# A change to a kernel

A Trainium2 kernel in raw Bass. Each change is traced through the code before it is run; then its result is given, and at the end why.

## The inputs

The reference program's inputs, by name, type and shape:

~~~text
L0_attn_src: float32 [4, 1024, 128]
L0_attn_ln1_g: float32 [128]
L0_attn_ln1_b: float32 [128]
L0_attn_ln2_g: float32 [128]
L0_attn_ln2_b: float32 [128]
L0_attn_W1: float32 [128, 512]
L0_attn_b1: float32 [512]
L0_attn_W2: float32 [512, 128]
L0_attn_b2: float32 [128]
L0_ffn_gate_w: float32 [8, 128]
L0_ffn_w1: float32 [8, 512, 128]
L0_ffn_b1: float32 [8, 512]
L0_ffn_w2: float32 [8, 128, 512]
L0_ffn_b2: float32 [8, 128]
L0_ffn_sw1: float32 [512, 128]
L0_ffn_sb1: float32 [512]
L0_ffn_sw2: float32 [128, 512]
L0_ffn_sb2: float32 [128]
L0_c: float32 [4, 128]
L0_wmod: float32 [128, 768]
~~~

## The kernel

This version passes the check below. Parts that the changes do not touch are left out, as marked.

~~~python
from contextlib import ExitStack
import concourse.bass as bass
from concourse import mybir
F32 = mybir.dt.float32
F16 = mybir.dt.float16
U8 = mybir.dt.uint8
BF16 = mybir.dt.bfloat16
I32 = mybir.dt.int32
ALU = mybir.AluOpType
ACT = mybir.ActivationFunctionType
AX = mybir.AxisListType
P = 128
D = 128
F = 512
B = 4
S = 1024
NT = 32
NU = 8
# ... lines 19 to 25 stand in the diff
NTL = 2 * NT * P // TOKS + 7
SHARED = NX - 1
# ... lines 28 to 42 left out
def steps(at, period=8, count=NU, late=None, later=0):
    out = {}
    for u in range(count):
# ... lines 46 to 52 stand in the diff
FF_1, FF_1B = steps(17, late="ff_1"), steps(19, late="ff_1b")
FF_R, FF_RB = steps(18, late="ff_r"), steps(20, late="ff_rb")
FF_2 = steps(21, late="ff_2")
LN3_A, LN3_N, LN3_B = steps(23, late="ln3_a"), steps(25, late="ln3_n"), steps(26, late="ln3_b")
LN4_A, LN4_N, LN4_B = steps(27, late="ln4_a"), steps(29, late="ln4_n"), steps(30, late="ln4_b")
PAYLOAD, H2_T = steps(32, late="payload"), steps(34, late="h2_T")
GATE, ROUTE_A, ROUTE_X = steps(35, late="gate"), steps(36, late="route_a"), steps(37, late="route_x")
# ... lines 60 to 68 left out
def adaln_block_kernel(nc, src, c_t, wmod, ln1_g, ln1_b, ln2_g, ln2_b, aw1, ab1, aw2, ab2,
                       gate_t, w1_t, b1_t, w2_t, b2_r, out):
    ctx = ExitStack()
    with ctx:
        def sb(name, shape, dt=F32, stack=ctx):
            return stack.enter_context(nc.sbuf_tensor(name, shape, dt))
        def sem(name):
            return ctx.enter_context(nc.semaphore(name))
        V, A, T, G, Y = nc.vector, nc.scalar, nc.tensor, nc.gpsimd, nc.sync
        X = sb("X", [P, NT, D])
        H = sb("H", [P, NT, D])
        MOD = sb("MOD", [P, B, 7, D])
        SA, CA1, GA, SB, CB1, GB, BA = range(7)
        rows = sb("rows", [P, 4, D])
# ... lines 83 to 95 left out
        ones2 = sb("ones2", [P, P], F16)
        nidx = sb("nidx", [2, 1])
# ... lines 98 to 110 stand in the diff
        mhalf = sb("mhalf", [P, 4])
        nmean = sb("nmean", [P, NSC, 4])
        PAY = sb("PAY", [P, 2, 4, 2, ROW], I32)
        RT = sb("RT", [P, 2, 4, 5, 8])
# ... lines 115 to 123 left out
        codes = sb("codes", [P, 8])
        eoff = sb("eoff", [P, 8])
        lower = sb("lower", [P, P], BF16)
        onesb = sb("onesb", [P, P], BF16)
        xh = sb("xh", [P, F], F16)
# ... lines 129 to 132 left out
        ps = [ctx.enter_context(nc.psum_tensor(f"ps{i}", [P, 512], F32)) for i in range(8)]
        SM, ST, VO = ps[0:2], ps[2:4], ps[4]
# ... lines 135 to 141 left out
        wm = sb("wm", [P, 768], F32, misc0)
        b2row = sb("b2row", [2, NX + 1, D], F32, misc0)
# ... lines 144 to 162 stand in the diff
        i32f = sb("i32f", [P, 16])
        nti = sb("nti", [P, 8])
        tri = sb("tri", [1, 8, 8])
# ... lines 166 to 183 left out
        g32 = sb("g32", [P, NG, 4 * TOKS])
        gh = sb("gh", [P, NG, 4 * TOKS], F16)
# ... lines 186 to 199 stand in the diff
        d_xt = [sem(f"d_xt{i}") for i in range(NR)]
        d_xm = [sem(f"d_xm{i}") for i in range(NM)]
        d_y = [sem(f"d_y{i}") for i in range(NY)]
# ... lines 203 to 218 stand in the diff
        v_scaled = [sem(f"v_scaled{i}") for i in range(4)]
        v_shifted = [sem(f"v_shifted{i}") for i in range(4)]
        s_pool = sem("s_pool")
        p_split, p_xb, p_att, p_rest, p_tok = (
            sem(f"p_{n}") for n in "split xb att rest tok".split())
        p_rstd = [sem(f"p_rstd{i}") for i in range(4)]
        p_shifted = [sem(f"p_shifted{i}") for i in range(4)]
# ... lines 226 to 230 left out
        def unit(t, u):
            return t[:, 4 * u:4 * u + 4, :]
# ... lines 233 to 241 left out
        def bank(*use):
            return MISC[bank_of[use][0]]
        def full(*use):
            i, before = bank_of[use]
            return m_full[i], before + 1
        def freed(*use):
            i, before = bank_of[use]
# ... lines 249 to 256 stand in the diff
        w2f = w2c[:].rearrange("p e j h d -> p (e j h d)").bitcast(U8)
        b2f = b2s[:].rearrange("p e d -> p (e d)").bitcast(U8)
        b1f = b1c[:].rearrange("p e j -> p (e j)")
        def turned(u):
            return unit(H, u).rearrange("p t d -> p (t d)").bitcast(F16).rearrange("p (h n) -> p h n", h=2)
# ... lines 262 to 265 left out
        def tensor_program():
# ... lines 267 to 274 left out
            def take(*use):
                ring.append(ring.pop(0))
# ... lines 277 to 355 stand in the diff
                    t = T.transpose(bk[:, 128 * j:128 * j + 128], view[:, j, :], ident[:])
                fill(t, name, u)
            def layer1(name, u, j, w1, xhi, xlo):
                bk = take(name, u, j)
                cs = slice(128 * j, 128 * j + 128)
# ... lines 361 to 363 left out
            def layer2(name, u, rh, rl, w2, brow):
                bk = take(name, u)
# ... lines 366 to 375 left out
            def modulate(b):
                for hlf in range(2):
                    bk = take("mod", b, hlf)
# ... lines 379 to 385 left out
            def first_layer(q, xhi, xlo, weights):
                for half in range(2):
                    bk = hold(4 + 2 * (q % 2) + half, ("first", q, half))
# ... lines 389 to 395 left out
            def second_layer(q, weights, bias):
                bk = take("second", q)
# ... lines 398 to 427 left out
            def expert_second(q):
                e = T.snap(columns.pop(q - NSH) * 2)
                second_layer(q, lambda j: [w2f[:, 4 * D * j + 2 * D * hl:][:, bass.ds(e, 2 * D)].bitcast(F16)
                                           for hl in range(2)], b2f[:, bass.ds(e >> 3, 2 * D)].bitcast(F16))
            for k in range(FIRST, LAST + 1):
                if k == ALIAS:
                    ring.insert(0, 3)
                if 0 <= k < 64:
# ... lines 436 to 444 stand in the diff
                        T.wait_ge(c_made, MADE["gt"])
                    T.wait_ge(*freed("h2T", u))
                    for t in range(4):
                        o = bk[:, 8 * t:8 * t + 8]
# ... lines 449 to 452 left out
                    fill(t, "gate", u)
                if k == -20:
# ... lines 455 to 468 stand in the diff
                    T.wait_ge(p_shifted[0], u + 1)
                    transposed("hT", u, unit(H, u))
                for u in X1_T.get(k, ()):
                    if norm_on_scalar(u):
                        T.wait_ge(p_shifted[1], u + 1)
                    else:
                        T.wait_ge(v_shifted[1], u - NU + 3)
# ... lines 476 to 495 left out
                for u in H2_T.get(k, ()):
                    bk = take("h2T", u).bitcast(F16)
# ... lines 498 to 502 left out
                for u in ROUTE_P.get(k, ()):
                    s = u % 2
                    bk = take("rank", u)
# ... lines 506 to 517 left out
                if k == COUNTS:
                    bk = take("counts")
                    T.wait_ge(v_car, NU + 1)
                    fill(T.matmul(bk[:, 0:8], onesb[:], CARB[:], start=True, stop=True), "counts")
                for t in ATT_A.get(k, ()):
                    bk = take("att", t)
# ... lines 524 to 534 left out
        def scalar_program():
# ... lines 536 to 580 left out
            for k in range(FIRST, LAST + 1):
                if k == ALIAS:
                    A.wait_ge(p_att, NT)
                if 0 <= k < 64:
                    for hf in range(2):
                        A.wait_ge(s_st, 2 * k + hf + 1)
                        A.activation(PT[:, k % 2, hf, :], ST[hf][:], ACT.Exp).then_inc(a_exp, 1)
                if 1 <= k <= 64:
# ... lines 589 to 596 stand in the diff
                    A.activation(pieces[n][1], staged(n), ACT.Copy).then_inc(a_split, 1)
                if k == -21:
# ... lines 599 to 628 stand in the diff
                    for j in range(2):
# ... lines 630 to 633 left out
                for u in H2_T.get(k, ()):
                    A.wait_ge(*full("h2T", u))
# ... lines 636 to 657 left out
                for u in ROUTE_X.get(k, ()):
                    ex = RT[:, u % 2, :, 0, :]
# ... lines 660 to 668 left out
        def vector_program():
            count = 0
            def did(ins):
                nonlocal count
                count += 1
                ins.then_inc(s_dve, 1)
                return count
# ... lines 676 to 698 left out
            def rest(u, j):
# ... lines 700 to 710 left out
            def tile_send(q):
# ... lines 712 to 723 left out
                else:
# ... lines 725 to 727 left out
                    V.tensor_tensor(ysb[:, i % NY], y, XM[:, i, :, 0:1].bitcast(F32).broadcast_to([P, 2, D]),
                                    ALU.mult).then_inc(frees("second", q), 1)
            normed = {}
            wide = [P, 4, 8]
# ... lines 732 to 747 stand in the diff
                        V.wait_ge(d_max, 16 * n)
                    V.tensor_copy(nmT[:], bank("nm", n)[0:32, 0:64].bitcast(F16)).then_inc(frees("nm", n), 1)
                for u in LN1_D.get(k, ()):
                    low("hT", u, hTh[:, u % 2, :], hTl[:, u % 2, :])
# ... lines 752 to 768 left out
                for u in ROUTE_A.get(k, ()):
                    s = u % 2
                    ex, lg = RT[:, s, :, 0, :], RT[:, s, :, 4, :]
                    V.wait_ge(*full("gate", u))
                    V.tensor_copy(lg, bank("gate", u)[:, 0:32].rearrange("p (t e) -> p t e", e=8)).then_inc(
                        frees("gate", u), 1)
# ... lines 775 to 777 left out
                for u in ROUTE_C.get(k, ()):
# ... lines 779 to 786 left out
                    V.wait_ge(s_dve, did(V.tensor_reduce(SLF[:, s], OO[:, s], AX.X, ALU.add)))
# ... lines 788 to 790 left out
                    V.wait_ge(s_dve, did(V.tensor_reduce(gs8[:, s], MB[:, s].rearrange("p t e -> p e t"), AX.X, ALU.add)))
# ... lines 792 to 804 stand in the diff
                    V.wait_ge(c_made, MADE["iota"])
                    V.wait_ge(c_made, MADE["tri"])
                    V.tensor_copy(cnt[:], bank("counts")[:, 0:8]).then_inc(frees("counts"), 1)
                    V.wait_ge(*freed("counts"))
                    V.wait_ge(s_dve, did(V.tensor_tensor(padf[:], cnt[0:1], base[0:1], ALU.add)))
# ... lines 810 to 824 left out
                    V.wait_ge(s_dve, did(V.tensor_tensor(eidf[:], eidf[:], oct8[:].unsqueeze(1).broadcast_to([1, NW, 8]),
                                                         ALU.mult)))
                    V.wait_ge(s_dve, did(V.tensor_reduce(word[:], eidf[:], AX.X, ALU.add)))
                    V.tensor_copy(EID[:], word[:]).then_inc(v_eid, 1)
                    V.wait_ge(s_dve, did(V.tensor_tensor(gj[:], ge[:], jump[:].unsqueeze(1).broadcast_to(tw), ALU.mult)))
                    V.wait_ge(s_dve, did(V.tensor_reduce(sums[:, 1], gj[:], AX.X, ALU.add)))
# ... lines 831 to 841 stand in the diff
                for u in LN1_B.get(k, ()):
                    b = u // 2
                    V.wait_ge(s_dve, mod_done[b])
                    scaled(0, u, unit(H, u), bc(MOD[:, b, CA1, :])).then_inc(v_scaled[0], 1)
# ... lines 846 to 869 left out
                for u in ROUTE_B.get(k, ()):
                    s = u % 2
                    ex, eq, p2 = (RT[:, s, :, n, :] for n in range(3))
# ... lines 873 to 905 left out
                for b in GATES.get(k, ()):
# ... lines 907 to 914 left out
                    V.tensor_tensor(MOD[:, b, GA, :], MOD[:, b, GA, :], rows[:, 2, :], ALU.mult).then_inc(v_gate, 1)
                    V.wait_ge(v_gate, b + 1)
                if k == -21:
                    V.wait_ge(a_sig, 1)
                    V.wait_ge(s_dve, did(V.tensor_scalar(sE[:], sE[:], 1.0, None, ALU.add)))
                    V.wait_ge(s_dve, did(V.reciprocal(sE[:], sE[:])))
# ... lines 921 to 935 stand in the diff
                for u in LN2_N.get(k, ()):
                    if not norm_on_scalar(u):
                        normalise(1, 8 + u, u, unit(H, u), unit(H, u))
                for u in LN3_N.get(k, ()):
                    if not norm_on_scalar(u):
                        normalise(2, u, u, unit(H, u), unit(H, u))
# ... lines 942 to 955 stand in the diff
                q = tile_of(k, "send")
                if q is not None:
                    tile_send(q)
            for u in range(NU):
# ... lines 960 to 964 left out
        def gpsimd_program():
            count = 0
            def did(ins):
                nonlocal count
                count += 1
                ins.then_inc(s_pool, 1)
                return count
            def select(tile, cond, fill, base_, pattern, cm):
                return G.affine_select(out=tile, in_=tile, compare_op=cond, fill=fill, base=base_, pattern=pattern,
                                       channel_multiplier=cm)
            def zeros_then(t, value=0.0):
                G.wait_ge(s_pool, did(G.memset(t, value)))
            def diag(t, base_=0):
                return select(t, ALU.not_equal, 1.0, base_, [[-1, t.shape[-1]]], 1)
# ... lines 979 to 986 left out
            def rest(u, j):
# ... lines 988 to 994 left out
            for k in range(FIRST, LAST + 1):
                if k == ALIAS:
                    G.wait_ge(p_att, NT)
                for u in FF_R.get(k, ()):
                    if u < 6:
                        rest(u, 1)
                for u in FF_RB.get(k, ()):
                    if u < 6:
                        rest(u, 3)
# ... lines 1004 to 1009 stand in the diff
                    rstd(0, u, u)
                for u in LN1_B.get(k, ()):
                    G.wait_ge(v_scaled[0], u + 1)
                    G.tensor_tensor(unit(H, u), unit(H, u), bc(MOD[:, u // 2, SA, :]), ALU.add).then_inc(p_shifted[0], 1)
                for u in RESIDUAL.get(k, ()):
                    G.wait_ge(v_gate, u // 2 + 1)
# ... lines 1016 to 1028 left out
                for t in range(4):
                    for u in DISPATCH[t].get(k, ()):
                        if t == 0:
                            G.wait_ge(v_slots, u + 1)
                            G.wait_ge(a_pay, u + 1)
# ... lines 1034 to 1036 left out
                                rows_d, bass.IndirectOffsetOnAxis(ap=SL[:, u % 2, c, t:t + 1], axis=0),
                                PAY[:, u % 2, t, c, :], None).then_inc(d_sent[u % 2], 16)
# ... lines 1039 to 1084 stand in the diff
                           channel_multiplier=4).then_inc(c_made, 1)
                    for e in range(8):
                        G.memset(codes[:, e:e + 1], float(8 - e))
                        z = G.memset(eoff[:, e:e + 1], float(e * CAP))
                    z.then_inc(c_made, 1)
                    G.wait_ge(d_small, 112)
# ... lines 1091 to 1103 left out
                for u in PAYLOAD.get(k, ()):
# ... lines 1105 to 1110 left out
                    half = PAY[:, u % 2].bitcast(F16)
# ... lines 1112 to 1119 left out
        def sync_program():
# ... lines 1121 to 1137 left out
            Y.dma_start(ab1c[:], ab1).then_inc(d_small, 16)
            Y.dma_start(b1c[:], b1_t.rearrange("p (e j) -> p e j", j=4)).then_inc(d_small, 16)
            for i, v in enumerate((ln1_g, ln1_b)):
                Y.dma_start(rows[:, i, :], v.rearrange("(a n) -> a n", a=1).broadcast_to([P, D])).then_inc(d_small, 16)
            for k in range(FIRST, LAST + 1):
                if k == ALIAS:
# ... lines 1144 to 1168 stand in the diff
                    Y.dma_start(staged(n), pieces[n][0]).then_inc(d_stg[n % NSTG], 16)
                if k == 69:
                    Y.wait_ge(c_made, MADE["padr"])
# ... lines 1172 to 1201 left out
def kernel(**inputs):
# ... lines 1203 to 1209 left out
    b2 = np.concatenate([i["L0_ffn_b2"], i["L0_ffn_sb2"][None]])
# ... lines 1211 to 1231 left out
~~~

## The check

Each version is built for the chip and then run in the instruction-level simulator with its race detector on. The run must end, and the outputs must be finite and agree with the reference within bounds. A version can fail by a data race, a semaphore race, a deadlock, NaN or inf, wrong values, a read of memory that it has not written, or a refusal by the build. The simulator fills memory that was never written with NaN and refuses most reads of bytes that still belong to an earlier tile. The race detector takes semaphore waits and drains, with what follows from them, as order. Queue order serves between TensorE's matmuls and transposes, except in the row-tile case below; on another engine it does not order a compute instruction's write after an earlier compute instruction's read, whatever the distance. It also counts as data races, when nothing orders them, two engines on one PSUM bank and 32-partition quadrant, reads included; two matmuls from different row tiles of one tiling mode into one bank and quadrant; and two Pool instructions in which different Q7 cores both read or both write the same 16 partitions, the cores being counted from each operand's start partition. A wait on an engine's compute instruction covers its earlier compute instructions. Most reads of SBUF or PSUM bytes last written under another tensor's name are refused, padding included.

## Change 1, to the kernel above

~~~diff
--- before.py
+++ after.py
@@ -19,7 +19,6 @@
 NX = 9
 EPS = 1e-5
 BIG = -1e9
-KB = S + 64
 TOKS = 256
 CAP = NT * P + TOKS
 ROW = D + 2
@@ -46,7 +45,10 @@
         k = LATE[u][late] + later if late in LATE.get(u, ()) else at + period * u
         out.setdefault(k, []).append(u)
     return out
-QUERIES, MAX_A, MAX_B, MAX_C = (steps(k, 4, 16) for k in (-11, -5, -4, -3))
+KEYS, VALUES, MAX_A, MAX_B, MAX_C = (steps(k, 4, 16) for k in (-8, -5, -2, -2, -1))
+PAIRS = steps(-1, 2, NT)
+AHEAD = 6
+STATIC = {-20: 0, -15: 1, -11: 2}
 LN1_A, LN1_N, LN1_B, LN1_C, LN1_D, RESIDUAL = (steps(k) for k in (-22, -19, -18, -16, -15, 9))
 LN2_A, LN2_N, LN2_B = steps(12, late="ln2_a"), steps(13, late="ln2_n"), steps(14, late="ln2_b")
 X1_T, X1_LO = steps(15, late="x1_T"), steps(16, late="x1_lo")
@@ -98,13 +100,9 @@
         stg = sb("stg", [P, NSTG, F])
         ident = sb("ident", [P, P])
         id16 = sb("id16", [P, P], F16)
-        idb = sb("idb", [P, P], BF16)
-        i2 = sb("i2", [64, 32], F16)
-        qm3 = sb("qm3", [96, 3, 4])
-        qmask = sb("qmask", [96, 4])
-        d32 = sb("d32", [32, 4, 32], BF16)
-        smm = sb("smm", [32, 3, 96], BF16)
-        stm = sb("stm", [P, 3, F], BF16)
+        own = sb("own", [64, 64], F16)
+        far = sb("far", [64, P], F16)
+        edge = sb("edge", [P, 2, P], BF16)
         st6 = sb("st6", [P, NSC, 4, 6])
         mv = sb("mv", [P, NSC, 4, 2])
         vn = sb("vn", [P, NSC, 4, 2])
@@ -144,19 +142,19 @@
         b2hi = sb("b2hi", [2, NX + 1, D], F16, misc0)
         misc0.close()
         att = ExitStack()
-        QB = sb("QB", [P, 4, 4, 8, 128], F16, att)
-        KS = sb("KS", [P, 4, 2, KB], F16, att)
-        QS = sb("QS", [96, 4, F], F16, att)
         PT = sb("PT", [P, 2, 2, F], F32, att)
-        VP = sb("VP", [P, 2, 16, 32], F32, att)
         OS = sb("OS", [P, 2, 2, 2, 64], F32, att)
+        atile = sb("atile", [P, 2, D], F32, att)
+        mx = sb("mx", [P, 2, 4, 8], F32, att)
+        nm = sb("nm", [P, 8, 4], F16, att)
+        nmT = sb("nmT", [32, 128], F16, att)
+        rden = sb("rden", [P, 2, 8, 2], F32, att)
+        VW = sb("VW", [P, 2, 2, 2, D], F32, att)
+        VP = sb("VP", [P, 2, 2, 8, 48], F32, att)
         hTh = sb("hTh", [P, 2, F], F16, att)
         hTl = sb("hTl", [P, 2, F], F16, att)
-        mx = sb("mx", [P, 2, 8, 4], F32, att)
-        nm = sb("nm", [P, 4, 8], F16, att)
-        nmT = sb("nmT", [32, 128], F16, att)
-        rden = sb("rden", [P, 2, 16], F32, att)
-        atile = sb("atile", [P, 2, D], F32, att)
+        QB = sb("QB", [P, 3, 8, 4, 2, 64], F16, att)
+        KS = sb("KS", [P, 3, 2, 8, 256], F16, att)
         att.close()
         cnt = sb("cnt", [P, 8])
         t32 = sb("t32", [P, 8, 16])
@@ -186,14 +184,18 @@
         gl = sb("gl", [P, NG, 4 * TOKS], F16)
         ysb = sb("ysb", [P, NY, 2, D])
         YB = sb("YB", [P, NT, D])
-        scr = nc.dram_tensor("scr_heads", (NU, 2, P, F), F16, kind="Internal").ap()
+        keys_d = nc.dram_tensor("scr_keys", (3, 8, 2, 8, B * S), F16, kind="Internal").ap()
+        queries_d = nc.dram_tensor("scr_queries", (16, 3, 8, 2, 8, 256), F16, kind="Internal").ap()
+        values_d = nc.dram_tensor("scr_values", (B * S, D), F32, kind="Internal").ap()
         rows_d = nc.dram_tensor("scr_rows", (8 * CAP + TOKS, ROW), I32, kind="Internal").ap()
         back_d = nc.dram_tensor("scr_back", (2 * NT * P, D), F32, kind="Internal").ap()
         d_x = [sem(f"d_x{u}") for u in range(NU)]
-        d_ct, d_wm, d_rows, d_small, d_one = sem("d_ct"), sem("d_wm"), sem("d_rows"), sem("d_small"), sem("d_one")
+        d_ct, d_wm, d_rows, d_small = sem("d_ct"), sem("d_wm"), sem("d_rows"), sem("d_small")
         d_stg = [sem(f"d_stg{i}") for i in range(NSTG)]
         d_hT = sem("d_hT")
-        d_heads = sem("d_heads")
+        d_kept = sem("d_kept")
+        d_keys = [sem(f"d_keys{i}") for i in range(3)]
+        d_values = [sem(f"d_values{i}") for i in range(2)]
         d_max = sem("d_max")
         d_sent = [sem(f"d_sent{i}") for i in range(2)]
         d_pads, d_out = sem("d_pads"), sem("d_out")
@@ -203,16 +205,16 @@
         d_back = [sem(f"d_back{u}") for u in range(NU)]
         c_made = sem("c_made")
         MADE = {name: n + 1 for n, name in enumerate(
-            "half id nidx qm d32 smm vp one id16 idb i2 stm ones onesb lower tok codes gt iota tri padr".split())}
+            "half id nidx own far onesb edge vp id16 ones lower tok codes gt iota tri padr".split())}
         m_full = [sem(f"m_full{i}") for i in range(8)]
         m_free = [sem(f"m_free{i}") for i in range(8)]
         s_sm, s_st, s_vo = sem("s_sm"), sem("s_st"), sem("s_vo")
-        a_sig, a_b2, a_hi, a_split, a_exp, a_vp, a_os, a_pay, a_ex = (
-            sem(f"a_{n}") for n in "sig b2 hi split exp vp os pay ex".split())
+        a_sig, a_b2, a_hi, a_split, a_exp, a_vp, a_os, a_pay, a_ex, a_far = (
+            sem(f"a_{n}") for n in "sig b2 hi split exp vp os pay ex far".split())
         a_norm = [sem(f"a_norm{i}") for i in range(4)]
         s_dve = sem("s_dve")
-        v_sig, v_silu, v_b2, v_halo, v_mod, v_gate, v_qb, v_max, v_nm, v_rest, v_res = (
-            sem(f"v_{n}") for n in "sig silu b2 halo mod gate qb max nm rest res".split())
+        v_sig, v_silu, v_edge, v_b2, v_own, v_mod, v_gate, v_max, v_nm, v_rest, v_res = (
+            sem(f"v_{n}") for n in "sig silu edge b2 own mod gate max nm rest res".split())
         v_lm, v_mb, v_slots, v_car, v_pad, v_eid, v_rwi, v_xT, v_g, v_y, v_out, v_x2 = (
             sem(f"v_{n}") for n in "lm mb slots car pad eid rwi xT g y out x2".split())
         v_seed = [sem(f"v_seed{i}") for i in range(4)]
@@ -249,8 +251,14 @@
             return m_free[i], before + 1
         def frees(*use):
             return m_free[bank_of[use][0]]
-        def vo_use(what, k):
-            return (1 if k == 0 else 2 * k) if what == "values" else min(2 * k + 3, 128)
+        def first_half(n):
+            return n % 4 == 0
+        def last_half(n):
+            return n % 4 == 3
+        def stored(n):
+            return n // 2 + (2 if n % 2 and not last_half(n) else 1)
+        def values_landed(n):
+            return 16 * sum(3 if first_half(i) or last_half(i) else 2 for i in range(n % 2, n + 1, 2))
         def norm_on_scalar(u):
             return u < NU - 2
         wflat1 = [w[:].rearrange("p e f -> p (e f)").bitcast(U8) for w in (w1h, w1l)]
@@ -277,79 +285,65 @@
                 return hold(ring[-1], use)
             def fill(ins, *use):
                 ins.then_inc(m_full[bank_of[use][0]], 1)
+            def window(k):
+                n, c = k // 4, k % 4
+                return lambda rows, g: KS[0:rows, n % 3, c % 2, g, P * (c // 2):P * (c // 2) + P]
+            def queries(k):
+                n, c = k // 4, k % 4
+                return lambda rows, g: QB[0:rows, n % 3, g, c].rearrange("p h q -> p (h q)")
+            def beyond(k):
+                return {0: 0, 15: 1}.get(k % 16)
             def scores(k):
-                n, j = k // 4, k % 4
-                b, jb = k // 16, k % 16
-                v = 1 if jb == 0 else 2 if jb == 15 else 0
-                if k == 0:
-                    T.wait_ge(c_made, MADE["stm"])
-                    T.wait_ge(c_made, MADE["idb"])
-                    T.wait_ge(d_one, 16)
-                if j == 0:
+                n, c = k // 4, k % 4
+                keys, query, v = window(k), queries(k), beyond(k)
+                if c == 0:
                     T.wait_ge(d_max, 16 * (n + 1))
                 for hf in range(2):
                     if k:
                         T.wait_ge(a_exp, 2 * (k - 1) + hf + 1)
-                    T.matmul(ST[hf][:], idb[:], stm[:, v, :], start=True, stop=False, skip_group_check=True)
-                    for gg in range(2):
-                        g = 2 * hf + gg
-                        t = T.matmul(ST[hf][:, 256 * gg:256 * gg + 256], KS[0:97, g, b % 2, 64 * jb:64 * jb + 128],
-                                     QB[0:97, n % 4, g, 2 * j:2 * j + 2, :].rearrange("p c x -> p (c x)"),
-                                     start=False, stop=(gg == 1), skip_group_check=True)
+                    if v is not None:
+                        T.matmul(ST[hf][:].rearrange("p (g x) -> p g x", x=P), edge[:, v],
+                                 onesb[:].unsqueeze(1).broadcast_to([P, 4, P]), start=True, stop=False,
+                                 skip_group_check=True)
+                    for gg in range(4):
+                        t = T.matmul(ST[hf][:, P * gg:P * gg + P], keys(121, 4 * hf + gg), query(121, 4 * hf + gg),
+                                     start=v is None, stop=True, skip_group_check=True)
                     t.then_inc(s_st, 1)
             def weigh(k):
                 T.wait_ge(a_exp, 2 * k + 2)
-                if k < 63:
-                    T.wait_ge(a_vp, k + 2)
-                else:
-                    T.wait_ge(a_os, k)
+                T.wait_ge(a_vp, k // 2 + 1)
+                if k >= 2:
+                    T.wait_ge(a_os, k - 1)
+                o = VO[:, P * (k % 2):P * (k % 2) + P]
                 for r in range(2):
                     for hh in range(2):
                         for j in range(4):
-                            h = 8 * r + 2 * j + hh
-                            g, hi = h // 4, h % 4
-                            p = PT[:, k % 2, g // 2, 256 * (g % 2):256 * (g % 2) + 256].rearrange(
-                                "p (c h q) -> p c h q", c=2, h=4)[:, :, hi, :]
-                            t = T.matmul(VO[32 * j:32 * j + 32, 64 * r:64 * r + 64].rearrange("p (c q) -> p c q", c=2),
-                                         VP[:, k % 2, h, :], p, start=(hh == 0), stop=(hh == 1),
-                                         tile_position=(0, 32 * j), skip_group_check=True)
+                            t = T.matmul(o[32 * j:32 * j + 32, 64 * r:64 * r + 64],
+                                         VP[:, (k // 2) % 2, k % 2, 4 * r + j, 16 * hh:16 * hh + 32],
+                                         PT[:, k % 2, r, P * j + 64 * hh:P * j + 64 * hh + 64],
+                                         start=(hh == 0), stop=(hh == 1), tile_position=(0, 32 * j), skip_group_check=True)
                 t.then_inc(s_vo, 1)
-            def smax(n, c):
-                i = c % 2
-                u = n // 2
-                cb = 8 * (n % 4) + c
-                v = 1 if cb == 0 else 2 if cb == 31 else 0
-                if n == 0 and c == 0:
-                    T.wait_ge(c_made, MADE["smm"])
-                    T.wait_ge(c_made, MADE["d32"])
-                    T.wait_ge(v_halo, 1)
+            def smax(k):
+                n, c = k // 4, k % 4
+                keys, query, v = window(k), queries(k), beyond(k)
+                if k == 0:
+                    T.wait_ge(c_made, MADE["edge"])
                 if c == 0:
-                    T.wait_ge(v_qb, n + 1)
-                if cb == 15:
-                    T.wait_ge(d_heads, 96 * (u + 2))
-                if 8 * n + c >= 2:
-                    T.wait_ge(v_max, 8 * n + c - 1)
-                T.matmul(SM[i][:, 0:384].rearrange("p (g k) -> p g k", g=4), d32[:].rearrange("p h q -> p (h q)"),
-                         smm[:, v].unsqueeze(1).broadcast_to([32, 4, 96]), start=True, stop=False, skip_group_check=True)
-                for g in range(4):
-                    t = T.matmul(SM[i][:, 96 * g:96 * g + 96], QB[0:96, n % 4, g, c, :],
-                                 KS[0:96, g, (u // 2) % 2, 32 * cb:32 * cb + 96], start=False, stop=(g == 3),
+                    if n < 3:
+                        T.wait_ge(v_own, n + 1)
+                        T.wait_ge(a_far, n + 1)
+                    T.wait_ge(d_keys[n % 3], 96 * (n // 3 + 1))
+                for hf in range(2):
+                    if k:
+                        T.wait_ge(v_max, 2 * (k - 1) + hf + 1)
+                    if v is not None:
+                        T.matmul(SM[hf][:].rearrange("p (g x) -> p g x", x=P), onesb[:],
+                                 edge[:, v].unsqueeze(1).broadcast_to([P, 4, P]), start=True, stop=False,
                                  skip_group_check=True)
-                t.then_inc(s_sm, 1)
-            def values(k):
-                b, jb = k // 16, k % 16
-                if k == 0:
-                    T.wait_ge(c_made, MADE["i2"])
-                elif k == 1:
-                    T.wait_ge(a_vp, 1)
-                else:
-                    T.wait_ge(a_os, k - 1)
-                if jb in (0, 6):
-                    T.wait_ge(d_heads, 96 * (2 * b + (jb == 6) + 1))
-                for g in range(4):
-                    t = T.matmul(VO[:, 32 * g:32 * g + 32], KS[0:64, g, b % 2, 64 * jb:64 * jb + 128], i2[:],
-                                 start=True, stop=True)
-                t.then_inc(s_vo, 1)
+                    for gg in range(4):
+                        t = T.matmul(SM[hf][:, P * gg:P * gg + P], query(120, 4 * hf + gg), keys(120, 4 * hf + gg),
+                                     start=v is None, stop=True, skip_group_check=True)
+                    t.then_inc(s_sm, 1)
             def transposed(name, u, view):
                 bk = take(name, u)
                 for j in range(4):
@@ -436,9 +430,14 @@
                     scores(k)
                 if 1 <= k <= 64:
                     weigh(k - 1)
-                if 0 <= k + 9 < 64:
-                    for c in range(2):
-                        smax((k + 9) // 4, 2 * ((k + 9) % 4) + c)
+                for n in MAX_B.get(k, ()):
+                    bk = take("nm", n)
+                    if n == 0:
+                        T.wait_ge(c_made, MADE["id16"])
+                    T.wait_ge(v_nm, n + 1)
+                    fill(T.transpose(bk[0:32, 0:64].bitcast(F16), nm[:].rearrange("p g c -> p (g c)"), id16[:]), "nm", n)
+                if 0 <= k + AHEAD < 64:
+                    smax(k + AHEAD)
                 for u in GATE.get(k, ()):
                     bk = take("gate", u)
                     if u == 0:
@@ -455,14 +454,6 @@
                     modulate(0)
                 for n in MODULATE.get(k, ()):
                     modulate(n + 1)
-                if 0 <= k + 1 < 64:
-                    values(k + 1)
-                for n in MAX_B.get(k, ()):
-                    bk = take("nm", n)
-                    if n == 0:
-                        T.wait_ge(c_made, MADE["id16"])
-                    T.wait_ge(v_nm, n + 1)
-                    fill(T.transpose(bk[0:32, 0:64].bitcast(F16), nm[:].rearrange("p g c -> p (g c)"), id16[:]), "nm", n)
                 for u in LN1_C.get(k, ()):
                     if u == 0:
                         T.wait_ge(c_made, MADE["id"])
@@ -589,8 +580,9 @@
                     n = k - 1
                     if n % 2 == 0 and n >= 4:
                         A.wait_ge(*full("att", n // 2 - 2))
-                    A.wait_ge(s_vo, vo_use("weigh", n))
-                    A.activation(OS[:, (n // 2) % 2, :, n % 2, :], VO[:, 0:128].rearrange("p (r q) -> p r q", r=2),
+                    A.wait_ge(s_vo, n + 1)
+                    A.activation(OS[:, (n // 2) % 2, :, n % 2, :],
+                                 VO[:, P * (n % 2):P * (n % 2) + P].rearrange("p (r q) -> p r q", r=2),
                                  ACT.Copy).then_inc(a_os, 1)
                 for n in SPLIT.get(k, ()):
                     A.wait_ge(d_stg[n % NSTG], 16 * (n // NSTG + 1))
@@ -599,30 +591,31 @@
                     A.wait_ge(d_ct, 16)
                     A.activation(sE[:], ct[:], ACT.Exp, scale=-1.0).then_inc(a_sig, 1)
                 if k == -14:
-                    A.wait_ge(c_made, MADE["one"])
-                    A.dma_start(KS[96:97].rearrange("p a b (c d) -> p (a b c) d", d=KB // 8),
-                                xh[0:64, 0:KB // 8]).then_inc(d_one, 16)
                     A.wait_ge(d_small, 112)
                     A.activation(b2hi[:], b2row[:], ACT.Copy).then_inc(a_b2, 1)
-                if 0 <= k + 1 < 64:
-                    n = k + 1
-                    if n == 0:
+                for m in PAIRS.get(k, ()):
+                    n = m // 2
+                    if m == 0:
                         A.wait_ge(c_made, MADE["vp"])
-                    A.wait_ge(s_vo, vo_use("values", n))
-                    vo = VP[:, n % 2].rearrange("p (i hh) c -> p i hh c", hh=2)
-                    for hh in range(2):
-                        z = A.activation(
-                            vo[:, :, hh, 16 * hh:16 * hh + 8],
-                            VO[:, 0:128].rearrange("p (i hh d) -> p i hh d", hh=2, d=8)[:, :, hh, :], ACT.Copy)
+                    A.wait_ge(d_values[n % 2], values_landed(n))
+                    if m >= 2:
+                        A.wait_ge(s_vo, 2 * m - 2)
+                    for w in range(2):
+                        z = A.activation(VP[:, m % 2, w].rearrange("p i (a x) -> p i a x", a=3)[:, :, 0:3:2, 0:8],
+                                         VW[:, n % 2, w, m % 2].rearrange("p (a i x) -> p i a x", a=2, x=8), ACT.Copy)
                     z.then_inc(a_vp, 1)
+                if k in STATIC:
+                    i = STATIC[k]
+                    if i == 0:
+                        A.wait_ge(c_made, MADE["far"])
+                    A.activation(KS[0:64, i].rearrange("p a g (w x) -> p (a g w) x", x=P),
+                                 far[:].unsqueeze(1).broadcast_to([64, 32, P]), ACT.Copy).then_inc(a_far, 1)
                 for u in LN1_C.get(k, ()):
                     if u >= 2:
-                        A.wait_ge(d_hT, 32 * (u - 1))
+                        A.wait_ge(d_hT, 144 * (u - 1))
                     high("hT", u, hTh[:, u % 2, :])
                 for u in X1_T.get(k, ()):
-                    if u == 0:
-                        A.wait_ge(d_one, 16)
-                    else:
+                    if u:
                         A.wait_ge(*full("ff1", u - 1, 3))
                     high("x1T", u, xh[:])
                 for u in FF_1.get(k, ()):
@@ -732,16 +725,11 @@
             for k in range(FIRST, LAST + 1):
                 if k == ALIAS:
                     V.wait_ge(p_att, NT)
-                for n in QUERIES.get(k, ()):
-                    V.wait_ge(d_heads, 96 * (n // 2 + 1))
-                    if n == 0:
-                        V.wait_ge(s_dve, masks_done)
-                    if n >= 4:
-                        V.wait_ge(s_st, 8 * (n - 3))
-                    q = QS[:, :, 256 * (n % 2):256 * (n % 2) + 256].rearrange("p g (c q) -> p g c q", q=32)
-                    for h in range(4):
-                        z = V.tensor_scalar(QB[0:96, n % 4, :, :, 32 * h:32 * h + 32], q, qmask[:, h:h + 1], None, ALU.mult)
-                    z.then_inc(v_qb, 1)
+                for n in MAX_A.get(k, ()):
+                    V.wait_ge(v_max, 8 * n + 8)
+                    if n:
+                        V.wait_ge(*full("nm", n - 1))
+                    V.tensor_scalar(nm[:], mx[:, n % 2].rearrange("p c g -> p g c"), -1.0, None, ALU.mult).then_inc(v_nm, 1)
                 for n in MAX_C.get(k, ()):
                     V.wait_ge(*full("nm", n))
                     if n:
@@ -792,13 +780,13 @@
                     V.wait_ge(s_dve, did(V.tensor_tensor(CAR[:], CAR[:], gs8[:, s], ALU.add)))
                     V.tensor_copy(CARB[:], CAR[:]).then_inc(v_car, 1)
                 for t in ATT_B.get(k, ()):
-                    o = bank("att", t)[:, 0:256].rearrange("p (h c) -> p h c", c=16)
+                    o = bank("att", t)[:, 0:256].rearrange("p (g h c) -> p g h c", h=2, c=16)
                     V.wait_ge(*full("att", t))
-                    V.wait_ge(s_dve, did(V.reciprocal(rden[:, t % 2, :], o[:, :, 8])))
+                    V.wait_ge(s_dve, did(V.reciprocal(rden[:, t % 2], o[:, :, :, 8])))
                     if t >= 2:
                         V.wait_ge(p_att, t - 1)
-                    V.tensor_tensor(atile[:, t % 2, :].rearrange("p (h d) -> p h d", d=8), o[:, :, 0:8],
-                                    rden[:, t % 2, :].unsqueeze(2).broadcast_to([P, 16, 8]), ALU.mult).then_inc(
+                    V.tensor_tensor(atile[:, t % 2, :].rearrange("p (h g d) -> p g h d", h=2, d=8), o[:, :, :, 0:8],
+                                    rden[:, t % 2].unsqueeze(3).broadcast_to([P, 8, 2, 8]), ALU.mult).then_inc(
                         frees("att", t), 1)
                 if k == COUNTS:
                     V.wait_ge(*full("counts"))
@@ -831,11 +819,6 @@
                     V.wait_ge(s_dve, did(V.scalar_tensor_tensor(sums[:, 1], til[:], float(TOKS), sums[:, 1], ALU.mult,
                                                                 ALU.add)))
                     V.tensor_scalar(RWI[:], sums[:, 1], float(8 * CAP), None, ALU.min).then_inc(v_rwi, 1)
-                for n in MAX_A.get(k, ()):
-                    V.wait_ge(v_max, 8 * n + 8)
-                    if n:
-                        V.wait_ge(*full("nm", n - 1))
-                    V.tensor_scalar(nm[:], mx[:, n % 2].rearrange("p c g -> p g c"), -1.0, None, ALU.mult).then_inc(v_nm, 1)
                 for u in LN1_A.get(k, ()):
                     V.wait_ge(d_x[u], 16)
                     stats(0, u, unit(X, u))
@@ -921,15 +904,21 @@
                     V.wait_ge(s_dve, did(V.tensor_tensor(sT[:], ct[:], sE[:], ALU.mult)))
                     V.tensor_copy(sBc[:], sT[:].unsqueeze(2).broadcast_to([P, 4, P])).then_inc(v_silu, 1)
                 if k == -14:
-                    for s in (0, KB - 32):
-                        z = V.memset(KS[0:96, :, :, s:s + 32], 0.0)
-                    z.then_inc(v_halo, 1)
-                    V.wait_ge(c_made, MADE["qm"])
-                    masks_done = did(V.tensor_reduce(qmask[:], qm3[:].rearrange("p s h -> p h s"), AX.X, ALU.add))
                     V.wait_ge(a_b2, 1)
                     V.wait_ge(c_made, MADE["nidx"])
                     V.wait_ge(s_dve, did(V.memset(b2s[:], 0.0)))
                     V.scalar_tensor_tensor(b2s[0:2], b2hi[:], nidx[:], b2row[:], ALU.mult, ALU.add).then_inc(v_b2, 1)
+                    V.wait_ge(v_b2, 1)
+                    V.memset(VW[0:32, 0, 0, 0], 0.0)
+                    V.memset(VW[96:P, 1, 1, 1], 0.0).then_inc(v_edge, 1)
+                if k in STATIC:
+                    i = STATIC[k]
+                    V.memset(KS[64:P, i], 1.0)
+                    V.memset(QB[64:P, i], 0.0)
+                    if i == 0:
+                        V.wait_ge(c_made, MADE["own"])
+                    V.tensor_copy(QB[0:64, i].rearrange("p g c h q -> p (g c h) q"),
+                                  own[:].unsqueeze(1).broadcast_to([64, 64, 64])).then_inc(v_own, 1)
                 if k == 4:
                     V.memset(CAR[:], 0.0)
                     V.memset(CARB[:], 0.0).then_inc(v_car, 1)
@@ -942,14 +931,15 @@
                 for u in LN4_N.get(k, ()):
                     if not norm_on_scalar(u):
                         normalise(3, 8 + u, u, unit(H, u), unit(X, u))
-                if 0 <= k + 9 < 64:
-                    n = (k + 9) // 4
-                    for c in range(2 * ((k + 9) % 4), 2 * ((k + 9) % 4) + 2):
-                        V.wait_ge(s_sm, 8 * n + c + 1)
-                        if c == 0 and n >= 2:
+                if 0 <= k + AHEAD < 64:
+                    i = k + AHEAD
+                    n, c = i // 4, i % 4
+                    for hf in range(2):
+                        V.wait_ge(s_sm, 2 * i + hf + 1)
+                        if c == 0 and hf == 0 and n >= 2:
                             V.wait_ge(v_nm, n - 1)
-                        V.tensor_reduce(mx[:, n % 2, c, :], SM[c % 2][:, 0:384].rearrange("p (g k) -> p g k", g=4), AX.X,
-                                        ALU.max).then_inc(v_max, 1)
+                        V.tensor_reduce(mx[:, n % 2, c, 4 * hf:4 * hf + 4], SM[hf][:].rearrange("p (g k) -> p g k", g=4),
+                                        AX.X, ALU.max).then_inc(v_max, 1)
                 q = tile_of(k, "rest")
                 if q is not None:
                     tile_rest(q)
@@ -1004,6 +994,8 @@
                 for u in LN3_A.get(k, ()):
                     rstd(2, u, u)
                 for t in ATT_B.get(k, ()):
+                    if t % 4 == 0:
+                        G.wait_ge(d_kept, 16 * (t // 4 + 1))
                     G.wait_ge(*freed("att", t))
                     G.tensor_tensor(H[:, t, :], H[:, t, :], atile[:, t % 2, :], ALU.add).then_inc(p_att, 1)
                 for u in LN1_A.get(k, ()):
@@ -1039,46 +1031,26 @@
                 for n in SPLIT.get(k, ()):
                     G.wait_ge(a_split, n + 1)
                     G.tensor_tensor(pieces[n][2], staged(n), pieces[n][1], ALU.subtract).then_inc(p_split, 1)
+                if k == -22:
+                    zeros_then(own[:])
+                    select(own[:], ALU.not_equal, 32768.0, 0, [[-1, 64]], 1).then_inc(c_made, 1)
+                    zeros_then(far[:])
+                    G.wait_ge(s_pool, did(select(far[:], ALU.is_ge, -32768.0, 0, [[1, P]], -1)))
+                    select(far[:], ALU.is_ge, -32768.0, 64, [[-1, P]], 1).then_inc(c_made, 1)
                 if k == -19:
-                    zeros_then(qm3[:], 1.0)
-                    G.wait_ge(s_pool, did(select(qm3[:], ALU.is_ge, 0.0, 0, [[-32, 3], [-8, 4]], 1)))
-                    select(qm3[:], ALU.is_ge, 0.0, 7, [[32, 3], [8, 4]], -1).then_inc(c_made, 1)
-                    zeros_then(d32[:])
-                    select(d32[:], ALU.not_equal, 1.0, 0, [[0, 4], [-1, 32]], 1).then_inc(c_made, 1)
-                    zeros_then(smm[:])
-                    G.wait_ge(s_pool, did(select(smm[:], ALU.is_ge, BIG, 0, [[0, 3], [1, 96]], -1)))
-                    G.wait_ge(s_pool, did(select(smm[:], ALU.is_ge, BIG, 64, [[0, 3], [-1, 96]], 1)))
-                    G.wait_ge(s_pool, did(select(smm[:, 1], ALU.is_ge, BIG, -32, [[1, 96]], 0)))
-                    select(smm[:, 2], ALU.is_ge, BIG, 63, [[-1, 96]], 0).then_inc(c_made, 1)
+                    G.memset(onesb[:], 1.0).then_inc(c_made, 1)
+                    zeros_then(edge[:])
+                    G.memset(edge[0:1, 0, 0:32], BIG)
+                    G.memset(edge[0:1, 1, 96:P], BIG).then_inc(c_made, 1)
                 if k == -14:
                     zeros_then(VP[:])
-                    for r in range(2):
-                        vv = VP[:, r].rearrange("p (i hh) c -> p i hh c", hh=2)
-                        for hh in range(2):
-                            z = G.memset(vv[:, :, hh, 16 * hh + 8:16 * hh + 9], 1.0)
-                    z.then_inc(c_made, 1)
-                    G.memset(xh[0:64, 0:KB // 8], 1.0).then_inc(c_made, 1)
+                    G.memset(VP[:].rearrange("p s w i (a x) -> p (s w i) a x", a=3)[:, :, 0:3:2, 8:9], 1.0).then_inc(c_made, 1)
                 if k == -11:
                     zeros_then(id16[:])
                     diag(id16[:]).then_inc(c_made, 1)
-                    zeros_then(idb[:])
-                    diag(idb[:]).then_inc(c_made, 1)
-                    zeros_then(i2[:])
-                    G.wait_ge(s_pool, did(diag(i2[:])))
-                    diag(i2[:], -32).then_inc(c_made, 1)
-                    zeros_then(stm[:])
-                    for v in range(3):
-                        m = stm[:, v, :].rearrange("p (gc h q) -> p gc h q", gc=4, h=4)
-                        for gg in range(2):
-                            mm = m[:, 2 * gg:2 * gg + 2]
-                            G.wait_ge(s_pool, did(select(mm, ALU.is_ge, BIG, 0, [[-32, 2], [0, 4], [-1, 32]], 1)))
-                            G.wait_ge(s_pool, did(select(mm, ALU.is_ge, BIG, 64, [[32, 2], [0, 4], [1, 32]], -1)))
-                    G.wait_ge(s_pool, did(select(stm[:, 1], ALU.is_ge, BIG, -32, [[0, F]], 1)))
-                    select(stm[:, 2], ALU.is_ge, BIG, 95, [[0, F]], -1).then_inc(c_made, 1)
                 if k == 4:
                     zeros_then(ones2[:])
                     G.memset(ones2[0:2], 1.0).then_inc(c_made, 1)
-                    G.memset(onesb[:], 1.0).then_inc(c_made, 1)
                     zeros_then(lower[:], 1.0)
                     select(lower[:], ALU.is_gt, 0.0, 0, [[1, P]], -1).then_inc(c_made, 1)
                     G.iota(TOK[:].rearrange("p (u t) c -> p u t c", t=4), pattern=[[F, NU], [1, 4], [NT * P, 2]], base=0,
@@ -1144,25 +1116,56 @@
                     Y.wait_ge(p_att, NT)
                 for n in MAX_C.get(k, ()):
                     Y.wait_ge(*freed("nm", n))
-                    if n >= 4:
-                        Y.wait_ge(s_st, 8 * (n - 3))
-                    Y.dma_start(QB[96:97, n % 4].rearrange("p g c x -> p (g c) x"), nmT[:]).then_inc(d_max, 16)
+                    Y.dma_start(QB[120:121, n % 3].rearrange("p g c h q -> p (g c) (h q)"), nmT[:]).then_inc(d_max, 16)
                 for u in LN1_D.get(k, ()):
-                    b, i = u // 2, u % 2
+                    if u:
+                        Y.wait_ge(d_kept, 16 * u)
+                        Y.wait_ge(d_hT, 144 * u)
+                    Y.wait_ge(p_shifted[0], u + 1)
+                    Y.dma_start(values_d[F * u:F * u + F, :].rearrange("(t p) d -> p t d", p=P), unit(H, u)).then_inc(d_kept, 16)
                     Y.wait_ge(*freed("hT", u))
-                    Y.dma_start(scr[u, 0], hTh[:, i, :]).then_inc(d_hT, 16)
-                    Y.dma_start(scr[u, 1], hTl[:, i, :]).then_inc(d_hT, 16)
-                    Y.wait_ge(d_hT, 32 * (u + 1))
-                    if u:
-                        Y.wait_ge(v_qb, 2 * u)
-                    if u % 2 == 0 and b >= 2:
-                        Y.wait_ge(s_st, 32 * (b - 1))
-                    off = 32 + F * (u % 2)
-                    part = [scr[u, hl].rearrange("(g r) n -> r g n", r=32) for hl in range(2)]
-                    for s, hl in enumerate((0, 1, 0)):
-                        Y.dma_start(KS[32 * s:32 * s + 32, :, b % 2, off:off + F], part[hl]).then_inc(d_heads, 16)
-                    for s, hl in enumerate((0, 0, 1)):
-                        Y.dma_start(QS[32 * s:32 * s + 32, :, :], part[hl]).then_inc(d_heads, 16)
+                    for i, part in enumerate((hTl, hTh, hTh)):
+                        Y.dma_start(keys_d[i, :, :, :, F * u:F * u + F].rearrange("d h g x -> (h g) d x"),
+                                    part[:, u % 2, :]).then_inc(d_hT, 16)
+                    for n in (2 * u, 2 * u + 1):
+                        for i, part in enumerate((hTh, hTh, hTl)):
+                            Y.dma_start(queries_d[n, i].rearrange("d h g x -> (h g) d x"),
+                                        part[:, u % 2, 256 * (n % 2):256 * (n % 2) + 256]).then_inc(d_hT, 16)
+                for n in KEYS.get(k, ()):
+                    if n < 3:
+                        Y.wait_ge(v_own, n + 1)
+                    else:
+                        Y.wait_ge(s_st, 8 * (n - 2))
+                    Y.wait_ge(d_hT, 144 * stored(n))
+                    for h in range(2):
+                        rows_ = slice(64 + 32 * h, 88 + 32 * h)
+                        Y.dma_start(QB[rows_, n % 3, :, :, h].rearrange("p g c q -> p (g c) q"),
+                                    queries_d[n, :, :, h].rearrange("s d g (c q) -> (s d) (g c) q", q=64)
+                                    ).then_inc(d_keys[n % 3], 16)
+                        keys = keys_d[:, :, h].rearrange("s d g x -> (s d) g x")
+                        for par in range(2):
+                            x = 256 * n - 32 + 64 * par
+                            lo = 32 if first_half(n) and par == 0 else 0
+                            hi = 224 if last_half(n) and par == 1 else 256
+                            Y.dma_start(KS[rows_, n % 3, par, :, lo:hi], keys[:, :, x + lo:x + hi]).then_inc(d_keys[n % 3], 16)
+                for n in VALUES.get(k, ()):
+                    if n < 2:
+                        Y.wait_ge(v_edge, 1)
+                    else:
+                        Y.wait_ge(a_vp, 2 * n - 2)
+                    Y.wait_ge(d_kept, 16 * stored(n))
+                    for par in range(2):
+                        x = 256 * n - 32 + 64 * par
+                        o = VW[:, n % 2, par]
+                        if par == 0 and first_half(n):
+                            Y.dma_start(o[32:P, 0], values_d[x + 32:x + P, :]).then_inc(d_values[n % 2], 16)
+                            Y.dma_start(o[:, 1], values_d[x + P:x + 2 * P, :]).then_inc(d_values[n % 2], 16)
+                        elif par == 1 and last_half(n):
+                            Y.dma_start(o[:, 0], values_d[x:x + P, :]).then_inc(d_values[n % 2], 16)
+                            Y.dma_start(o[0:96, 1], values_d[x + P:x + P + 96, :]).then_inc(d_values[n % 2], 16)
+                        else:
+                            Y.dma_start(o, values_d[x:x + 2 * P, :].rearrange("(w p) d -> p w d", p=P)).then_inc(
+                                d_values[n % 2], 16)
                 for n in LOAD.get(k, ()):
                     if n >= NSTG:
                         Y.wait_ge(p_split, n - NSTG + 1)
~~~

### Trace

1. Hunks in order.
- Constants: `KB` goes; new schedules KEYS (-8+4n), VALUES (-5+4n), MAX_A and MAX_B (-2+4n), MAX_C (-1+4n), PAIRS (-1+2m), `AHEAD = 6`, `STATIC`.
- SBUF: `own`, `far`, `edge` replace the masks; the `att` stack is reordered, with new `VW` [P,2,2,2,D], `VP` [P,2,2,8,48], `QB` [P,3,8,4,2,64], `KS` [P,3,2,8,256].
- DRAM `keys_d`, `queries_d`, `values_d`; semaphores `d_kept`, `d_keys[3]`, `d_values[2]`, `a_far`, `v_edge`, `v_own`; new `MADE` order.
- TensorE: `scores`, `weigh`, `smax` rewritten (ST, SM, VO halves); `values` removed; the nm transpose moves up.
- ScalarE: VO half copy, `VP` from `VW`, `far` into `KS[0:64]`.
- VectorE: QUERIES removed, MAX_A moved, memsets of `VW`, `KS`, `QB`, `own` copy, new `mx` layout.
- GpSimd: `d_kept` wait, new constants.
- Sync: LN1_D stores, KEYS, VALUES, max row to partition 120.

2. Space, `att` stack per partition. Before: QB 32768, KS 17408, QS 4096, PT 8192, VP 4096, OS 2048, hTh and hTl 4096, small ones about 1.7 KiB, roughly 74 KB. After: PT 8192, OS 2048, atile 1024, VW 4096, VP 6144, hTh and hTl 4096, QB 24576, KS 24576, small ones 0.7 KiB, roughly 75.5 KB. The removed `stm` and `smm` free 3.6 KB. Net growth is below zero.

3. `MADE` against GpSimd's increments: own, far (k=-22), onesb, edge (-19), vp (-14), id16 (-11), ones, lower (4). The list order matches. Where "half id nidx" are incremented is left out.

4. Who writes `KS` and `QB` before `smax(0)` at k=-6? Rows 0:64 of `KS` come from ScalarE (`a_far`), rows 64:128 from `V.memset(KS[64:P, i], 1.0)`, and `QB` from a memset and the `own` copy, the last of which increments `v_own`. `smax` waits `v_own`, `a_far` n+1 for n<3 and `d_keys` 96·(n//3+1): 2·(1+2) = 6 DMAs of 16, which is 96. KEYS waits `v_own` n+1 before overwriting the memset rows. The max DMA into `QB[120:121]` follows `freed("nm", n)`, which descends from `smax` of n, hence from `v_own`. Ordered.

5. Slot reuse of `KS`/`QB`: KEYS(3) waits `s_st` 8, all scores of n=0. `smax(0..3)` precede `scores(3)` on TensorE, so that wait covers them. KEYS(3) sits at k=4, `scores(3)` at k=3: no cycle. The removed `s_st` wait in MAX_C is replaced by queue position: KEYS(n) at -8+4n waits `s_st` 8(n-2) on Sync before MAX_C(n) at -1+4n.

6. `d_hT`: each unit gives 3+6 = 9 DMAs, 144. LN1_D(u) waits 144u before issuing more, so batches do not mix. `stored(1)`=2 and LN1_D(1) is at k=-7, before KEYS(1) at -4. `stored(5)`=4, LN1_D(3) at 9, KEYS(5) at 12. `stored(2)`=2 at k=0, LN1_D(2) at 1 comes after. `stored(3)`=2 at k=4, while LN1_D(2) has already issued on the same queue after waiting 288; the value 288 was passed before those issues, so the wait is unambiguous. ScalarE's 144(u-1) at LN1_C(u), k=-16+8u: 144 for u=2, and Sync waits 144 before adding. Consistent.

7. `d_values`: `values_landed(0)`=48, (1)=32, (2)=80, (3)=80. VALUES(n≥2) waits `a_vp` 2n-2, the pairs of n-2, before rewriting slot n%2. ScalarE's wait for the previous total precedes that increment. Clean.

8. The `VW` edges. `VW[0:32,0,0,0]` is zeroed for n=0; n=2 shares slot 0 and overwrites it with finite values, later read for n=4 under a masked weight of zero. `VW[96:P,1,1,1]` is zeroed, then n=1 writes it fully; the DMA waits `v_edge`. All written under the name `VW`. The memsets at k=-14 land in bytes shared with the `misc0` tensors if the stacks alias: PT, OS, atile, mx, nm, nmT, rden take about 12 KB first, while `wm` 3072, `b2row` 5120 and `b2hi` 2560 plus unprinted tensors (lines 135 to 141) could reach there; `V.wait_ge(v_b2, 1)` orders the b2 reads. The STATIC writes at k=-20 go to `QB` at about 26 KB onward. The unprinted tensors prevent a sum.

9. Index check in PAIRS: `VW[:, n % 2, w, m % 2]` has par=w, window=m%2. `weigh(k)` uses `VP[:, (k//2)%2, k%2]`; chunk c has par c%2 and column half c//2 = m%2. Agreement. `VP` writes columns 0:8 and 32:40, ones at 8 and 40; hh=0 reads 0:32 (head a=0 at 0), hh=1 reads 16:48 (head a=1 at 16). Matches `(h g d)` in `atile`.

10. `VP` reuse: PAIRS(m) waits `s_vo` 2m-2, weighs of pair m-2 done. PAIRS(2) at k=3 needs `weigh(1)` at k=2. `weigh(k)` waits `a_vp` k//2+1. Closed.

11. VO is `ps[4]`, one bank. `weigh(k)` writes `VO[:, P*(k%2):…]` over all four quadrants (`o[32*j:32*j+32]`, j=0..3). ScalarE reads `VO[:, P*(n%2):…]`, all 128 partitions, after `s_vo` n+1, and increments `a_os`. Is copy n ordered before `weigh(n+1)`? The direct wait is `a_os` k-1, so `weigh(1)` has none and `weigh(2)` waits copy 0 only. Indirect order: `weigh(k)` waits `a_exp` 2k+2, the exps of ScalarE step k. ScalarE step s runs exp(s), then copy(s-1). Copy(k-1) is at step k, after exp(k), so that wait covers only copies up to k-2. The other wait is `a_vp` k//2+1, PAIRS(m=k//2) at step 2m-1, after the copy in that step. For k=1: m=0, step -1. For k=2: m=1, step 1, covering copy(0), whereas copy(1) is needed. For k=3: step 1 again. Never enough.

12. Does TensorE's own order help? `weigh(k)` runs at TensorE step k+1 after `scores(k+1)`, which waits `a_exp` 2k+1 and 2k+2, again exp(k). Earlier at step k the nm take and `smax` wait on VectorE or on ScalarE's earlier work. In the old code `values(k+1)` at step k waited `a_os` k, before `weigh(k)` at step k+1; that block is removed and its wait with it. So `weigh(1)`, writing columns 128:256, and copy(0), reading columns 0:128, are unordered: copy(0) waits only `s_vo` 1. TensorE's loop partly holds unprinted waits, but those tie to specific units, not every k. The Trainium skill, "PSUM — Partial Sum Buffer", states that two engines on one bank and quadrant collide even at disjoint columns, and the check counts this as a data race.

13. Remaining places. `G.memset(edge[0:1, 0, 0:32])` and its neighbour write disjoint bytes from the same core. `scores` with v None uses `start=True` on each disjoint 128-column group; each overwrites, no accumulation lost. With v set, the edge matmul clears the bank, sets all 512 columns, and the four groups add. `values_d` reads `unit(H,u)`; GpSimd's write of `H` waits `d_kept`. Operands at partitions 0:120 and 0:121 start at 0. The DRAM-side rearranges `(h g) d x` with 8-element partition groups depend on builder behaviour not printed; a refusal there is possible but not shown.

14. Ranking. A build refusal would come first but no printed line forces one. The VO bank conflict between `weigh(1)` and the copy of `weigh(0)`'s result at k=1 to 2 is unordered on every schedule and repeats each step. Aliasing with `misc0` is only possible. The forecast is a data race on `ps[4]`.

Verdict before the run: it fails with a data race (chance of passing: 6 in 100).

### Result

The version failed with a data race.

~~~text
PsumBankConflict: PSUM bank conflict (core 0): PE WRITE(ps4) and the earlier Activation READ(ps4) both use PSUM bank 4, partitions 0-31, and nothing orders them: the earlier instruction is Activation instruction #32 and engine PE is only synchronized with Activation instructions through #31.
Prior Instruction I-7981 : ACT Activation wait:S[s_vo]>=1 out=[dt.float32@OS_set:[[512, 128], [128, 2], [1, 64]]] in=[dt.float32@ps4_set:[[512, 128], [1, 128]], 0, 1, 0] func=ActivationFunctionType.Copy  update:S[a_os]++1
Current Instruction I-225 :  PE Matmult wait:S[a_vp]>=1 out=[dt.float32@ps4_set+128:[[512, 32], [1, 64]]] in=[dt.float32@PT_set+1024:[[2048, 128], [1, 64]], dt.float32@VP_set+384:[[1536, 128], [1, 32]]] start_tensor_calc=True stop_tensor_calc=False tile_size=(128, 32) tile_position=(0, 0) 
~~~

## Trying a fix

Steps 11 and 12 found this fault. PE I-225 is `weigh(1)`, writing `ps4` from column 128; Activation #32, I-7981, is copy 0, reading columns 0 to 127. The `a_os` wait must reach `k`, covering copy `k-1`, starting with `weigh(1)`.

~~~diff
--- before.py
+++ after.py
@@ -313,6 +313,6 @@
                 T.wait_ge(a_exp, 2 * k + 2)
                 T.wait_ge(a_vp, k // 2 + 1)
-                if k >= 2:
-                    T.wait_ge(a_os, k - 1)
+                if k:
+                    T.wait_ge(a_os, k)
                 o = VO[:, P * (k % 2):P * (k % 2) + P]
                 for r in range(2):
~~~

`weigh(k)` now follows copy `k-1`, so the two engines never share bank 4 at once. No deadlock is expected: that copy needs only `weigh(k-1)` and earlier work, and `scores(k+1)` is issued before the new wait. `SM` and `ST` already have matching waits per half. No space or count changes. The remaining risk is a later fault in the rewritten attention path that this early race hid. Chance of passing: 77 in 100.

The patched version passed the check.

The pass confirms that the `a_os` wait, raised to `k` and begun at `weigh(1)`, closes the fault, and that no later fault trips the check; the patched version was not run on a chip. It is a real cure. It gives up only the overlap of a `weigh` with the previous copy, so the column halves of `VO` no longer serve a purpose. No second place needed mending.

## Why change 1 failed

The rule is the one in the Trainium skill, "PSUM — Partial Sum Buffer": two engines must be kept apart by bank and quadrant, so disjoint columns of `VO` protect nothing. Before the change, the removed `values(k + 1)` stood on TensorE ahead of `weigh(k)`. It waited `a_os` k for k = 1 to 62. For k = 0 it waited `a_vp` 1, when no copy had yet been made. `weigh(63)` waited `a_os` 63 itself. The old `weigh(k)` also waited `a_vp` k + 2 for k below 63. ScalarE makes that increment at step k, after copy k - 1, so from k = 1 this wait ordered the pair too. The new `k // 2 + 1` gave that cover up.

On a chip an overlap raises `PSUM_COLLISION` and colliding reads mostly return wrong data, per that page; a chip run is not run.

The trace in hindsight. Steps 11 and 12 decided it, and their order of events for the k=1 pair holds.

Step 12, "In the old code `values(k+1)` at step k waited `a_os` k": true for k=1 to 62 only. The step also leaves out the old `a_vp` wait of `weigh(k)`, which the change weakened.

Step 14, "repeats each step", is not shown: the message names only the k=1 pair, and TensorE's waits for `att` (lines 524 to 534) are left out and may order some later steps.

Steps 3, 8 and 12 rested in part on left-out lines. The patched version changes only the `a_os` wait and passes, so neither the `misc0` aliasing of step 8 nor the rearrange refusal of step 13 trips the check.

To carry over. When a change double-buffers a matmul output as column halves of one PSUM bank and relaxes the wait by one trip, check that each TensorE write is still ordered, directly or through other waits, with every access of that bank and quadrant by another engine. Also list the waits lost with any removed TensorE block, and those whose count the change lowers.
